# A change to a kernel

A Trainium2 kernel in raw Bass. Each change is traced through the code before it is run; then its result is given, and at the end why.

## The inputs

From the reference program:

~~~python
kernel_name = 'mk_flamingo_gated_d1_seqx_r4_eba8a0'
~~~

The reference program's inputs, by name, type and shape:

~~~text
x: float32 [2, 1024, 256]
ctx_1024: float32 [2, 77, 256]
g_xattn: float32 [1]
g_ffn: float32 [1]
L0_xattn_Wq: float32 [256, 256]
L0_xattn_bq: float32 [256]
L0_xattn_Wk: float32 [256, 256]
L0_xattn_bk: float32 [256]
L0_xattn_Wv: float32 [256, 256]
L0_xattn_bv: float32 [256]
L0_xattn_Wo: float32 [256, 256]
L0_xattn_bo: float32 [256]
L0_ffn_router_w: float32 [256, 8]
L0_ffn_w_in: float32 [8, 256, 256]
L0_ffn_b_in: float32 [8, 256]
L0_ffn_w_out: float32 [8, 256, 256]
L0_ffn_b_out: float32 [8, 256]
~~~

## The kernel

This version passes the check below. Parts that the changes do not touch are left out, as marked.

~~~python
from contextlib import ExitStack
import numpy as np
import concourse.bass as bass
from concourse import mybir
F32 = mybir.dt.float32
F32R = mybir.dt.float32r
F16 = mybir.dt.float16
I32 = mybir.dt.int32
U32 = mybir.dt.uint32
ALU = mybir.AluOpType
ACT = mybir.ActivationFunctionType
AX_X = mybir.AxisListType.X
P = 128
BATCH, SEQ, D = 2, 1024, 256
KV, NH, DH = 77, 16, 16
E, TOPK = 8, 2
TOK = BATCH * SEQ
TILES = TOK // P
BLK = 4
BLOCKS = TILES // BLK
BN = BLK * P
HH = NH // 2
HALF = HH * KV
CH = 5
XP = 3
REST = 2 * KV - P
PAD = 32 - REST
HT = TILES // BATCH
STAGES = [(0, 8), (8, 12), (12, 16)]
SIZE = [t1 - t0 for t0, t1 in STAGES]
GROUP = [0, 0, 1]
GT = [12, 4]
PAIRS = [GT[n] * P * TOPK for n in range(2)]
NT = [(PAIRS[n] - E) // P + E for n in range(2)]
JB = NT[0]
ALL = NT[0] + NT[1]
Q = TOPK * HT
SEGS = 3 * E
PACK = 8
WORDS = [-(-NT[n] // PACK) for n in range(2)]
LIST = WORDS[0] * PACK
XRING = 14
W = D + 1
XL = 8
HOLD = 15
REP = 12
YU = 5
YZ = 3
YC_AT = JB + 9
COMBINE_AT = JB + 7
YRING = 16
EPS = 1e-5
AFTER = {
# ... lines 54 to 92 left out
def empty_slots():
    t = np.zeros((NT[0] * P, W), np.float32)
    t[:, D] = PAIRS[0] + np.arange(NT[0] * P)
    return t
def build(nc, a, place):
    ctx = ExitStack()
    with ctx:
        early, late = ExitStack(), ExitStack()
        def sb(name, shape, dt, st=ctx):
            return st.enter_context(nc.sbuf_tensor(name, shape, dt))
        def sem(name):
            return ctx.enter_context(nc.semaphore(name))
# ... lines 105 to 117 left out
        zT_lo = sb("zT_lo", [P, 2, BN], F32R)
        c_sb = sb("c_sb", [P, 2, BN], F32)
        cT_hi = sb("cT_hi", [P, 2, BN], F32R)
        cT_lo = sb("cT_lo", [P, 2, BN], F32R)
# ... lines 122 to 157 left out
        def setup_view(n):
            at[0] += n
            return prob[:, at[0] - n:at[0]]
# ... lines 161 to 170 left out
        def mo(name, shape, dt):
            return sb(name, shape, dt, late)
# ... lines 173 to 215 left out
        def pair(name, n=2):
            return ctx.enter_context(nc.psum_tensor(name, [P, n, 512], F32))
        pG = pair("pG")
        pM = pair("pM")
        pA = pair("pA", 4)
        pS, pV = pA[:, 0:2, :], pA[:, 2:4, :]
        pL = [pG, pG, pM, pG]
        pR = [pG, pS, pG]
        slots = [nc.dram_tensor(f"slots{n}", [NT[n] * P, W], F32, kind="Internal").ap() for n in range(2)]
        y_rows = [nc.dram_tensor(f"y_rows{n}", [PAIRS[0] + NT[n] * P, D], F32, kind="Internal").ap()
                  for n in range(2)]
        s_x = [sem(f"s_x{b}") for b in range(BLOCKS)]
        s_ctx, s_wk, s_wv, s_cst, s_sel = sem("s_ctx"), sem("s_wk"), sem("s_wv"), sem("s_cst"), sem("s_sel")
        s_wq, s_wo, s_bias, s_brow, s_rw = sem("s_wq"), sem("s_wo"), sem("s_bias"), sem("s_brow"), sem("s_rw")
        s_stage = [sem("s_stage0"), sem("s_stage1")]
        s_bst = [sem("s_bst0"), sem("s_bst1")]
        s_fill = [sem(f"s_fill{n}") for n in range(BATCH)]
        s_first = [[sem(f"s_first{s}{h}") for h in range(2)] for s in range(len(STAGES))]
        s_second = [sem(f"s_second{s}") for s in range(len(STAGES))]
        pos_ready, row_ready, dst_ready = sem("pos_ready"), sem("row_ready"), sem("dst_ready")
        s_xl = [sem(f"s_xl{r}") for r in range(XL)]
        s_ys = [sem(f"s_ys{r}") for r in range(YRING)]
        s_yc = [sem(f"s_yc{t}") for t in range(GT[0] // 2)]
        s_out = sem("s_out")
        s_last, last_ready = [sem(f"s_last{t}") for t in range(GT[1])], sem("last_ready")
        dve_step, pool_step, act_step = sem("dve_step"), sem("pool_step"), sem("act_step")
        rep_ready, wq_h, wo_h, tg_ready = sem("rep_ready"), sem("wq_h"), sem("wo_h"), sem("tg_ready")
        wq_ready, wo_ready = sem("wq_ready"), sem("wo_ready")
        k_ps, kt_ready, v_ps, v_raw, v_ready, warm_ready = sem("k_ps"), sem("kt_ready"), sem("v_ps"), sem("v_raw"), sem("v_ready"), sem("warm_ready")
        kh_ready, kl_ready, k1_ready, ones_ready = sem("kh_ready"), sem("kl_ready"), sem("k1_ready"), sem("ones_ready")
        bo_ps, ob_ready, cst_ready, m_zero = sem("bo_ps"), sem("ob_ready"), sem("cst_ready"), sem("m_zero")
        bst_zero, bst_used, btab_ready, stage_used = sem("bst_zero"), sem("bst_used"), sem("btab_ready"), sem("stage_used")
        var1, var2, rstd1, rstd2 = sem("var1"), sem("var2"), sem("rstd1"), sem("rstd2")
        z_ready, zT_ps, z_hi, z_lo = sem("z_ready"), sem("zT_ps"), sem("z_hi"), sem("z_lo")
        q_ps, q_hi, q_lo = sem("q_ps"), sem("q_hi"), sem("q_lo")
        sm_ps, sm_red, mT_ps, m_ready = sem("sm_ps"), sem("sm_red"), sem("mT_ps"), sem("m_ready")
        s_ps, exp_done, pv_ps, normed = sem("s_ps"), sem("exp_done"), sem("pv_ps"), sem("normed")
        den_ps, c_hi, c_lo, o_ps = sem("den_ps"), sem("c_hi"), sem("c_lo"), sem("o_ps")
        x1_ready, z2_ready, z2T_ps, z2T_ready = sem("x1_ready"), sem("z2_ready"), sem("z2T_ps"), sem("z2T_ready")
        lg_ps, lg_ready = sem("lg_ps"), sem("lg_ready")
        dif_ready, e_ready, m_done, rank_ps = sem("dif_ready"), sem("e_ready"), sem("m_done"), sem("rank_ps")
        rank_taken = sem("rank_taken")
        ex_ready = sem("ex_ready")
        xT_ps, x_hi, x_lo = sem("xT_ps"), sem("x_hi"), sem("x_lo")
        h_ps, h_ready, hT_ps, h_hi, h_lo = sem("h_ps"), sem("h_ready"), sem("hT_ps"), sem("h_hi"), sem("h_lo")
        y_ps, y_ready, combined, out_ready = sem("y_ps"), sem("y_ready"), sem("combined"), sem("out_ready")
        def c(name):
            lo, hi = place[name]
            return cst[:, lo:hi]
        ident = c("ident")
        x_t = a["x"].rearrange("(b t p) d -> b p t d", p=P, t=BLK)
        out_t = a["out"].rearrange("(b t p) d -> b p t d", p=P, t=2)
        y_t = y_rows[0][0:PAIRS[0], :].rearrange("(k b t p) d -> k b p t d", p=P, t=2, k=TOPK)
        z2 = [z[:].rearrange("p (t w) -> p t w", w=W) for z in (z2a, z2b)]
        brow = z2a[0:1, 5 * W:5 * W + D]
        def y_of(k, u):
            if u == YU:
                return z2a[:, k * 2 * D:(k + 1) * 2 * D].rearrange("p (t d) -> p t d", t=2)
            if u >= YZ:
                return (cT_hi, cT_lo)[k][:, u - YZ, :].bitcast(F32).rearrange("p (t d) -> p t d", t=2)
            return yc[k][:, 2 * u:2 * u + 2, :]
        out_last = a["out"][GT[0] * P:TOK, :].rearrange("(t p) d -> t p d", p=P)
        def last_y(k, t):
            return yc[k][:, t, :]
        def z2_rows(b):
            return z2[b // 2][:, b % 2 * BLK:(b % 2 + 1) * BLK, 0:D]
        def xs(b):
            return x_sb[:, b * BLK:(b + 1) * BLK, :]
        def pz(b):
            return pG if b <= 1 else pM
        def m_slot(b, h):
            return (b + 1) % 2 if b else h
        def maxima(b, h):
            return b + 2 if b else h + 1
        def unit(blk, half):
            return (2 * blk + half) % 3
# ... lines 292 to 294 left out
            def two(w):
                return w.rearrange("(k p) n -> p k n", p=P)
# ... lines 297 to 329 left out
            def rows_sent(s):
                for h in range(2):
                    sp.wait_ge(s_first[s][h], 16 * (SIZE[s] // 2))
                sp.wait_ge(s_second[s], 16 * SIZE[s])
# ... lines 334 to 348 left out
            def outputs_there(n):
                for r in range(YRING):
                    sp.wait_ge(s_ys[r], 16 * len(range(r, (JB, ALL)[n], YRING)))
            def load_last(t):
                sp.dma_start(last_y(0, t), y_rows[1][t * P:(t + 1) * P, :]).then_inc(s_last[t], 16)
            def load_outputs(at):
                for k in range(TOPK):
                    sp.dma_start(y_of(k, at), y_t[k, at]).then_inc(s_yc[at], 16)
            def store(u):
                sp.wait_ge(out_ready, u + 1)
                sp.dma_start(out_t[u], x_sb[:, 2 * u:2 * u + 2, :]).then_inc(s_out, 16)
# ... lines 360 to 376 left out
        def _(pool):
            step = [0]
            def link(ins):
                step[0] += 1
                ins.then_inc(pool_step, 1)
                pool.wait_ge(pool_step, step[0])
            def inv_std(which, n, src, done):
                pool.wait_ge(src, n + 1)
                if which or n >= 3:
                    pool.wait_ge((z_ready, z2_ready)[which], n)
                link(nc.gpsimd.tensor_scalar(veps[:, which, :], mv[:, which, :, 1], EPS, None, ALU.add))
                link(nc.gpsimd.tensor_tensor(rstd[:, which, :], veps[:, which, :], half[:], ALU.pow))
                nc.gpsimd.tensor_tensor(nb[:, which, :], nm[:, which, :], rstd[:, which, :],
                                        ALU.mult).then_inc(done, 1)
            def split_weights(u0, u1):
                for u in range(u0, u1):
                    e, which = u // 2, u % 2
                    sl = slice(e * 2 * D, (e + 1) * 2 * D)
                    pool.wait_ge(s_stage[u % 2], 16 * (u // 2 + 1))
                    link(nc.gpsimd.tensor_copy(w_hi[which][:, sl], stage[:, u % 2, :]))
                    nc.gpsimd.tensor_tensor(w_lo[which][:, sl], stage[:, u % 2, :],
                                            w_hi[which][:, sl].bitcast(F32),
                                            ALU.subtract).then_inc(stage_used, 1)
# ... lines 400 to 403 left out
            def key_blocks(b, part, dst, done):
                for h in range(2):
                    nc.gpsimd.tensor_tensor(
                        dst[b][:, h, :].rearrange("p (h n) -> p h n", n=KV),
                        part[:, h, b * KV:(b + 1) * KV].unsqueeze(1).broadcast_to([P, HH, KV]),
                        c("mask_k").unsqueeze(2).broadcast_to([P, HH, KV]), ALU.mult).then_inc(done, 1)
            def key_columns(b, part, dst, done):
                for s, n, at in ((0, KV, 0), (1, P - KV, KV)):
                    nc.gpsimd.tensor_tensor(
                        dst[b][:, :, at:at + n], part[:, :, b * KV:b * KV + n],
                        c("parity")[:, s:s + 1].unsqueeze(1).broadcast_to([P, 2, n]), ALU.mult).then_inc(done, 1)
                for h in range(2):
                    nc.gpsimd.tensor_tensor(
                        dst[b][:, h, P:2 * P].rearrange("p (r c) -> p r c", c=32),
                        part[:, h, (b + 1) * KV - 32:(b + 1) * KV].unsqueeze(1).broadcast_to([P, 4, 32]),
                        c("mask_kr").rearrange("p (r c) -> p r c", c=32), ALU.mult).then_inc(done, 1)
            inv_std(0, 0, var1, rstd1)
            pool.wait_ge(wq_h, 1)
# ... lines 422 to 428 left out
            def value_block(n):
                b, part = n // 2, n % 2
                pool.wait_ge(v_raw, n + 1)
                size = (32, P)[part]
                parts = "p (a c) -> p a c"
                nc.gpsimd.tensor_tensor(
                    vb[:, b, part, :].rearrange(parts, c=size), vraw[:, n, :].rearrange(parts, c=size),
                    c(("mask_vm", "mask_vr")[part]).unsqueeze(1).broadcast_to([P, D // size, size]),
                    ALU.mult).then_inc(v_ready, 1)
            value_block(0)
            value_block(1)
# ... lines 440 to 461 left out
            def number_rows(s, k, h):
                t0, n = STAGES[s][0] % HT, SIZE[s] // 2
                pool.wait_ge(z2_ready, s + 2)
                if k:
                    pool.wait_ge(s_first[s][h], 16 * n)
                row = k * GT[GROUP[s]] + (0, 8, 0)[s] + h * n
                nc.gpsimd.tensor_copy(z2[int(s > 0)][:, t0 + h * n:t0 + (h + 1) * n, D:W],
                                      c("out_row")[:, row:row + n].unsqueeze(2)).then_inc(row_ready, 1)
            def send(s, k, t):
                q, h = k * SIZE[s] + t, 2 * t // SIZE[s]
                if q == 0:
                    pool.wait_ge(pos_ready, s + 1)
                    pool.wait_ge(s_fill[GROUP[s]], 16)
                if t % (SIZE[s] // 2) == 0:
                    pool.wait_ge(row_ready, 4 * s + 2 * k + h + 1)
                pool.indirect_dma_start(
                    out=slots[GROUP[s]], out_offset=bass.IndirectOffsetOnAxis(ap=pos_u[:, s, q:q + 1], axis=0),
                    in_=z2[int(s > 0)][:, STAGES[s][0] % HT + t, :], in_offset=None,
                ).then_inc(s_second[s] if k else s_first[s][h], 16)
            def scatter(j):
                pool.wait_ge(y_ready, j + 1)
                pool.wait_ge(dst_ready, j + 1)
                pool.indirect_dma_start(
                    out=y_rows[int(j >= JB)], out_offset=bass.IndirectOffsetOnAxis(ap=dst_i[:, j:j + 1], axis=0),
                    in_=y_sb[:, j % YRING, :], in_offset=None,
                ).then_inc(s_ys[j % YRING], 16)
            def send_stage(s):
                n = SIZE[s] // 2
                number_rows(s, 0, 0)
                number_rows(s, 0, 1)
                for t in range(SIZE[s]):
                    send(s, 0, t)
                    if s == 0 and t == 4:
                        inv_std(1, 2, var2, rstd2)
                for h in range(2):
                    number_rows(s, 1, h)
                    for t in range(h * n, (h + 1) * n):
                        send(s, 1, t)
# ... lines 500 to 506 left out
            for i in range(TOPK * SIZE[2]):
                k, t = i // SIZE[2], i % SIZE[2]
                if k and t % 2 == 0:
                    number_rows(2, 1, t // 2)
                send(2, k, t)
# ... lines 512 to 515 left out
        def _(act):
            act.wait_ge(s_ctx, 16)
            ctx4 = ctxT.rearrange("p k (b n) -> p k b n", b=BATCH)
            for k in range(2):
                nc.scalar.activation(ctx_rep[:, k, :, 0:KV], ctx4[:, k, :, :], ACT.Copy)
                nc.scalar.activation(ctx_rep[:, k, :, KV:P], ctx4[:, k, :, 0:P - KV], ACT.Copy)
                for b in range(BATCH):
                    last = nc.scalar.activation(ctx_rep[:, k, b, P:2 * P].rearrange("p (r c) -> p r c", c=32),
                                                ctx4[:, k, b, KV - 32:KV].unsqueeze(1).broadcast_to([P, 4, 32]),
                                                ACT.Copy)
            last.then_inc(rep_ready, 1)
            act.wait_ge(s_wq, 16)
            nc.scalar.activation(wq_hi[:].rearrange("p k n -> p (k n)"), stage[:, 0, :], ACT.Copy).then_inc(wq_h, 1)
            def split_z(b):
                act.wait_ge(zT_ps, 2 * b + 2)
                if b >= 1:
                    act.wait_ge(q_ps, 2 * b)
                for k in range(2):
                    nc.scalar.activation(zT_hi[:, k, :], pz(b)[:, k, :], ACT.Copy).then_inc(z_hi, 1)
            def split_q(b, h):
                act.wait_ge(q_ps, 2 * b + h + 1)
                if 2 * b + h >= 3:
                    act.wait_ge(s_ps, XP * (2 * b + h - 2))
                nc.scalar.activation(qT_hi[:, unit(b, h), :], pG[:, h, :], ACT.Identity,
                                     bias=bcol[:, h:h + 1]).then_inc(q_hi, 1)
            def negate_max(b, h):
                act.wait_ge(mT_ps, maxima(b, h))
                src = pG if b == 0 and h == 0 else pM
                nc.scalar.activation(m_sb[:, m_slot(b, h), :], src[:, 0, :], ACT.Copy,
                                     scale=-1.0).then_inc(m_ready, 1)
            def exp(b, s):
                h, t = s // XP, s % XP
                act.wait_ge(s_ps, 2 * XP * b + s + 1)
                if b >= 1 and t == 0:
                    act.wait_ge(pv_ps, 2 * (b - 1) + h + 1)
                at = (h * CH + 2 * t) * BN
                n = 1 if t == 2 else 2
                banks = pA[:, 2 * t % 4:2 * t % 4 + n, :]
                nc.scalar.activation(prob[:, at:at + n * BN].rearrange("p (a n) -> p a n", n=BN), banks,
                                     ACT.Exp).then_inc(exp_done, 1)
            def split_c(b):
                act.wait_ge(normed, 2 * (b + 1))
                if b >= 1:
                    act.wait_ge(o_ps, b)
                nc.scalar.activation(cT_hi[:], c_sb[:], ACT.Copy).then_inc(c_hi, 1)
            def copy_z2(b):
                act.wait_ge(z2T_ps, b + 1)
                if b >= 1:
                    act.wait_ge(lg_ps, b)
                nc.scalar.activation(z2T[:], pL[b][:], ACT.Copy).then_inc(z2T_ready, 1)
            def scaled(which, src, dst, done):
                for i in range(BLK):
                    last = nc.scalar.activation(dst[:, i, :], src[:, i, :], ACT.Identity, bias=nb[:, which, i:i + 1],
                                                scale=rstd[:, which, i:i + 1])
                last.then_inc(done, 1)
            def norm1(b):
                act.wait_ge(rstd1, b + 1)
                act.wait_ge(zT_ps, 2 * b)
                scaled(0, xs(b), z_sb, z_ready)
            def norm2(b):
                act.wait_ge(rstd2, b + 1)
                if b == 0:
                    act.wait_ge(bst_used, 2)
                    act.wait_ge(ob_ready, 1)
                elif b == 2:
                    act.wait_ge(q_ps, 2 * BLOCKS)
                    act.wait_ge(zT_ps, 2 * BLOCKS)
                    act.wait_ge(s_ps, XP * BLOCKS)
                scaled(1, xs(b), z2_rows(b), z2_ready)
            def router_exp(n):
                act.wait_ge(dif_ready, n + 1)
                t0 = n * GT[0]
                g = gd[:, t0:t0 + GT[n], :]
                nc.scalar.activation(g, g, ACT.Exp).then_inc(e_ready, 1)
            def take_v(n):
                act.wait_ge(v_ps, n + 1)
                nc.scalar.activation(vraw[:, n, :], pV[:, n % 2, 0:D], ACT.Copy).then_inc(v_raw, 1)
            act.wait_ge(s_bias, 16)
            split_z(0)
            take_v(0)
            take_v(1)
            split_q(0, 0)
            split_q(0, 1)
            act.wait_ge(s_sel, 16)
            nc.scalar.activation(sel[:].rearrange("p h n -> p (h n)"), sel_f, ACT.Copy).then_inc(cst_ready, 1)
            take_v(2)
            take_v(3)
            negate_max(0, 0)
            nc.scalar.activation(tri16[:, 0, :], c("tri"), ACT.Copy)
            nc.scalar.activation(ones_a[:], c("ones_a"), ACT.Copy)
            nc.scalar.activation(ones_b[:], c("ones_b"), ACT.Copy).then_inc(ones_ready, 1)
            act.wait_ge(s_wo, 16)
            nc.scalar.activation(wo_hi[:].rearrange("p k n -> p (k n)"), stage[:, 1, :], ACT.Copy).then_inc(wo_h, 1)
            act.wait_ge(s_brow, 32)
            nc.scalar.activation(tg[:], gates_in[:], ACT.Tanh).then_inc(tg_ready, 1)
            act.wait_ge(v_ps, 4)
            act.wait_ge(cst_ready, 1)
            for b in range(3):
                if b:
                    split_c(b - 1)
                exp(b, 0)
                exp(b, 1)
                split_z(b + 1)
                exp(b, 2)
                if b < 2:
                    act.dma_start(slots[b], a["empty"][0:NT[b] * P, :]).then_inc(s_fill[b], 16)
                if b == 0:
                    negate_max(0, 1)
                split_q(b + 1, 0)
                if b:
                    norm2(b - 1)
                else:
                    act.wait_ge(v_ready, 4)
                exp(b, 3)
                split_q(b + 1, 1)
                if b == 0:
                    act.wait_ge(k1_ready, 10)
                exp(b, 4)
                exp(b, 5)
                if b:
                    copy_z2(b - 1)
                if b < 2:
                    norm1(b + 2)
                negate_max(b + 1, 1)
            split_c(2)
            for s in range(3):
                exp(3, s)
            for s in range(3, 6):
                exp(3, s)
            norm2(2)
            split_c(3)
            copy_z2(2)
            def x_high(j):
                act.wait_ge(xT_ps, j + 1)
                if j >= 2:
                    act.wait_ge(h_ps, j - 1)
                nc.scalar.activation(xT_hi[:, j % 2, :], pS[:, 0, 0:D], ACT.Copy).then_inc(x_hi, 1)
            def gelu(j):
                act.wait_ge(h_ps, j + 1)
                if j >= 2:
                    act.wait_ge(hT_ps, j - 1)
                nc.scalar.activation(h_sb[:, j % 2, :], pM[:, j % 2, 0:D],
                                     ACT.Gelu_apprx_tanh).then_inc(h_ready, 1)
            def h_high(j):
                act.wait_ge(hT_ps, j + 1)
                if j >= 2:
                    act.wait_ge(y_ps, j - 1)
                nc.scalar.activation(hT_hi[:, j % 2, :], pS[:, 1, 0:D], ACT.Copy).then_inc(h_hi, 1)
            def take_y(j):
                act.wait_ge(y_ps, j + 1)
                if j >= YRING:
                    act.wait_ge(s_ys[j % YRING], 16 * (j // YRING))
                nc.scalar.activation(y_sb[:, j % YRING, :], pV[:, j % 2, 0:D], ACT.Copy).then_inc(y_ready, 1)
            def last_norm(i):
                if i == 0:
                    act.wait_ge(rstd2, BLOCKS)
                ins = nc.scalar.activation(z2_rows(3)[:, i, :], xs(3)[:, i, :], ACT.Identity,
                                           bias=nb[:, 1, i:i + 1], scale=rstd[:, 1, i:i + 1])
                if i == BLK - 1:
                    ins.then_inc(z2_ready, 1)
# ... lines 676 to 701 left out
        def _(dve):
            step = [0]
            def link(ins):
                step[0] += 1
                ins.then_inc(dve_step, 1)
                dve.wait_ge(dve_step, step[0])
            def stats(which, src, done):
                for i in range(BLK):
                    last = nc.vector.bn_stats(st6[:, which, i, :], src[:, i, :])
                link(last)
                for i in range(BLK):
                    last = nc.vector.bn_aggr(mv[:, which, i, :], st6[:, which, i, :])
                link(last)
                nc.vector.tensor_scalar(nm[:, which, :], mv[:, which, :, 0], -1.0, None, ALU.mult).then_inc(done, 1)
            def stats1(b):
                dve.wait_ge(s_x[b], 16)
                if b >= 1:
                    dve.wait_ge(rstd1, b)
                stats(0, xs(b), var1)
            def norm1(b):
                dve.wait_ge(rstd1, b + 1)
                if b >= 1:
                    dve.wait_ge(zT_ps, 2 * b)
                for i in range(BLK):
                    last = nc.vector.tensor_scalar(z_sb[:, i, :], xs(b)[:, i, :], mv[:, 0, i, 0:1],
                                                   rstd[:, 0, i:i + 1], ALU.subtract, ALU.mult)
                last.then_inc(z_ready, 1)
            def split_z(b):
                for k in range(2):
                    dve.wait_ge(z_hi, 2 * b + k + 1)
                    nc.vector.tensor_tensor(zT_lo[:, k, :], pz(b)[:, k, :], zT_hi[:, k, :].bitcast(F32),
                                            ALU.subtract).then_inc(z_lo, 1)
            def split_q(b, h):
                dve.wait_ge(q_hi, 2 * b + h + 1)
                u = unit(b, h)
                nc.vector.scalar_tensor_tensor(out=qT_lo[:, u, :], in0=pG[:, h, :], scalar=bcol[:, h:h + 1],
                                               in1=qT_hi[:, u, :].bitcast(F32), op0=ALU.add,
                                               op1=ALU.subtract).then_inc(q_lo, 1)
            def reduce_max(b, h, i):
                n = 8 * b + 4 * h + i
                if n == 0:
                    dve.wait_ge(m_zero, 2)
                elif i == 0 and (b == 0 or h == 0):
                    dve.wait_ge(mT_ps, b + 1)
                dst = mx[:, i, :].rearrange("p (r c) -> p r c", c=32)
                for g in range(2):
                    dve.wait_ge(sm_ps, 2 * n + g + 1)
                    nc.vector.tensor_reduce(dst[:, 2 * g:2 * g + 2, 2 * h:2 * h + 2],
                                            pM[:, g, 0:4 * KV].rearrange("p (r s n) -> p r s n", s=2, n=KV),
                                            AX_X, ALU.max).then_inc(sm_red, 1)
            def refine(b, h):
                dve.wait_ge(den_ps, 2 * b + h + 1)
                if b >= 1 and h == 0:
                    dve.wait_ge(c_hi, b)
                link(nc.vector.reciprocal(c_sb[:, h, :], pA[:, 3, :]))
            def normalise_attention(b, h):
                n = 2 * b + h
                dve.wait_ge(pv_ps, n + 1)
                nc.vector.tensor_tensor(c_sb[:, h, :], pA[:, 2, :], c_sb[:, h, :], ALU.mult).then_inc(normed, 1)
            def split_c(b):
                dve.wait_ge(c_hi, b + 1)
                if b >= 1:
                    dve.wait_ge(o_ps, b)
                nc.vector.tensor_tensor(cT_lo[:], c_sb[:], cT_hi[:].bitcast(F32), ALU.subtract).then_inc(c_lo, 1)
            def residual(b):
                if b == 0:
                    dve.wait_ge(tg_ready, 1)
                dve.wait_ge(o_ps, b + 1)
                x4 = xs(b).rearrange("p (a t) d -> p a (t d)", a=2)
                nc.vector.scalar_tensor_tensor(out=x4, in0=pG[:], scalar=tg[:, 0:1], in1=x4,
                                               op0=ALU.mult, op1=ALU.add).then_inc(x1_ready, 1)
            def residual_part(b, a):
                if a == 0:
                    dve.wait_ge(o_ps, b + 1)
                x4 = xs(b).rearrange("p (a t) d -> p a (t d)", a=2)
                ins = nc.vector.scalar_tensor_tensor(out=x4[:, a, :], in0=pG[:, a, :], scalar=tg[:, 0:1],
                                                     in1=x4[:, a, :], op0=ALU.mult, op1=ALU.add)
                if a == 1:
                    ins.then_inc(x1_ready, 1)
            def stats2_part(b, a):
                if a == 0:
                    dve.wait_ge(x1_ready, b + 1)
                    dve.wait_ge(rstd2, b)
                for i in (2 * a, 2 * a + 1):
                    last = nc.vector.bn_stats(st6[:, 1, i, :], xs(b)[:, i, :])
                link(last)
                for i in (2 * a, 2 * a + 1):
                    last = nc.vector.bn_aggr(mv[:, 1, i, :], st6[:, 1, i, :])
                link(last)
                if a == 1:
                    nc.vector.tensor_scalar(nm[:, 1, :], mv[:, 1, :, 0], -1.0, None, ALU.mult).then_inc(var2, 1)
            def stats2(b):
                dve.wait_ge(x1_ready, b + 1)
                if b >= 1:
                    dve.wait_ge(rstd2, b)
                stats(1, xs(b), var2)
            def take_logits(b):
                dve.wait_ge(lg_ps, b + 1)
                got = pL[b][:, 0, 0:BLK * REP * E].rearrange("p (t c) -> p t c", c=REP * E)
                nc.vector.tensor_copy(lg[:, b * BLK:(b + 1) * BLK, :], got[:, :, 0:E]).then_inc(lg_ready, 1)
# ... lines 802 to 805 left out
            for h in range(2):
                dve.wait_ge(k_ps, h + 1)
                last = nc.vector.tensor_scalar(kT[:, h, :], pS[:, h, 0:2 * KV], bcol[:, 2 + h:3 + h],
                                               DH ** -0.5, ALU.add, ALU.mult)
            link(last)
            link(nc.vector.tensor_copy(kT_hi[:].bitcast(F32R), kT[:]))
# ... lines 812 to 814 left out
            for h in range(2):
                nc.vector.tensor_tensor(
                    kb_hi[0][:, h, :].rearrange("p (h n) -> p h n", n=KV),
                    kT_hi[:, h, 0:KV].unsqueeze(1).broadcast_to([P, HH, KV]),
                    c("mask_k").unsqueeze(2).broadcast_to([P, HH, KV]), ALU.mult).then_inc(kh_ready, 1)
            stats1(1)
            split_q(0, 0)
# ... lines 822 to 826 left out
            def output_bias():
# ... lines 828 to 833 left out
                dve.wait_ge(s_brow, 32)
                link(nc.vector.tensor_tensor(brow[0:1, :], pG[0:1, 0, 0:D], brow[0:1, :], ALU.add))
                dve.wait_ge(m_zero, 1)
                link(nc.vector.tensor_copy(obias[0:1, :], brow[0:1, :]))
                nc.vector.tensor_tensor(obias[64:65, :], brow[0:1, :], obias[0:1, :].bitcast(F32),
                                        ALU.subtract).then_inc(ob_ready, 1)
            def over_e(t, n):
                return t[:, 0:SIZE[n]].unsqueeze(2).broadcast_to([P, SIZE[n], E])
            def e8(n):
                return c("iota_e8").unsqueeze(1).broadcast_to([P, SIZE[n], E])
            def by_e(t, n):
                return t[:, 0:E * SIZE[n]].rearrange("p (e t) -> p e t", e=E)
            def choose(n, k):
# ... lines 847 to 853 left out
                link(nc.vector.tensor_tensor(t_, from_, over, ALU.is_equal))
                link(nc.vector.tensor_tensor(t_, t_, e8(n), ALU.mult))
                link(nc.vector.tensor_reduce(red1[:, 0:s], t_, AX_X, ALU.min))
                link(nc.vector.tensor_tensor(hot, e8(n), over_e(red1, n), ALU.is_equal))
                if k == 0:
                    link(nc.vector.scalar_tensor_tensor(out=pr[:, 0:s, :], in0=hot, scalar=-3.0e38, in1=from_,
                                                        op0=ALU.mult, op1=ALU.add))
                else:
                    nc.vector.tensor_tensor(m16[:, 0:s, :], m1[:, 0:s, :], hot, ALU.add).then_inc(m_done, 1)
            def gates_start(n):
                t0, t1 = n * GT[0], n * GT[0] + GT[n]
                nc.vector.tensor_tensor(gd[:, t0:t1, 0:E], lg[:, t0:t1, :],
                                        topl[:, 0, t0:t1].unsqueeze(2).broadcast_to([P, GT[n], E]), ALU.subtract)
                link(nc.vector.tensor_tensor(gd[:, t0:t1, E], topl[:, 1, t0:t1], topl[:, 0, t0:t1], ALU.subtract))
                nc.vector.tensor_copy(gsum[:, t0:t1], topl[:, 0, t0:t1]).then_inc(dif_ready, 1)
            def gates_end(n):
                t0, t1 = n * GT[0], n * GT[0] + GT[n]
                dve.wait_ge(e_ready, n + 1)
                link(nc.vector.tensor_reduce(gsum[:, t0:t1], gd[:, t0:t1, 0:E], AX_X, ALU.add))
                link(nc.vector.reciprocal(ptop[:, 0, t0:t1], gsum[:, t0:t1]))
                link(nc.vector.tensor_scalar(ptop[:, 0, t0:t1], ptop[:, 0, t0:t1], tg[:, 1:2], None, ALU.mult))
                link(nc.vector.tensor_tensor(ptop[:, 1, t0:t1], ptop[:, 0, t0:t1], gd[:, t0:t1, E], ALU.mult))
            def count(n):
                s = SIZE[n]
                ps = pR[n][:, 1, :]
                dve.wait_ge(rank_ps, n + 1)
                nc.vector.tensor_copy(rk[:, 0:s, :], ps[:, 0:s * E].rearrange("p (t e) -> p t e", e=E))
                nc.vector.tensor_copy(by_e(cnt, n), ps[:, s * E:2 * s * E].rearrange("p (t e) -> p e t", e=E)
                                      ).then_inc(rank_taken, 1)
                dve.wait_ge(rank_taken, n + 1)
                link(nc.vector.tensor_tensor_scan(inc[:, 0:E * s], c(f"not_first_{s}"), cnt[:, 0:E * s], 0.0,
                                                  ALU.mult, ALU.add))
                nc.vector.tensor_tensor(base[:, 0:E * s], inc[:, 0:E * s], cnt[:, 0:E * s], ALU.subtract)
                return by_e(inc, n)[:, :, s - 1]
            def ceil_tiles(src, to):
                link(nc.vector.tensor_scalar(nt_i[:, to:to + E], src, float(P - 1), None, ALU.add))
                link(nc.vector.tensor_scalar(nt_s[:, to:to + E], nt_i[:, to:to + E], 7, None, ALU.logical_shift_right))
                link(nc.vector.tensor_copy(nt[:, to:to + E], nt_s[:, to:to + E]))
            def segments(upto):
                link(nc.vector.tensor_tensor_scan(ends[:, 0:upto], c("ones_s")[:, 0:upto], seg[:, 0:upto], 0.0,
                                                  ALU.mult, ALU.add))
                link(nc.vector.tensor_tensor(starts[:, 0:upto], ends[:, 0:upto], seg[:, 0:upto], ALU.subtract))
            def count_first():
                got = count(0)
                nc.vector.tensor_copy(total[:], got)
                nc.vector.tensor_copy(nt_i[:, 0:E], got)
                link(nc.vector.tensor_scalar(nt_i[:, E:2 * E], got, float(P - 1), None, ALU.add))
                link(nc.vector.tensor_scalar(nt_s[:], nt_i[:], 7, None, ALU.logical_shift_right))
                link(nc.vector.tensor_copy(nt[:], nt_s[:]))
                nc.vector.tensor_copy(seg[:, 0:E], nt[:, 0:E])
                link(nc.vector.tensor_tensor(seg[:, E:2 * E], nt[:, E:2 * E], nt[:, 0:E], ALU.subtract))
                segments(2 * E)
                nc.vector.tensor_scalar(limit[:], ends[:, 0:2 * E], float(P), None, ALU.mult)
                link(nc.vector.tensor_tensor(lead[:], starts[:, E:2 * E], nt[:, 0:E], ALU.subtract))
                link(nc.vector.scalar_tensor_tensor(out=up[:], in0=lead[:], scalar=float(P), in1=total[:],
                                                    op0=ALU.mult, op1=ALU.add))
            def count_second():
                link(nc.vector.tensor_tensor(tot2[:], total[:], count(1), ALU.add))
                ceil_tiles(tot2[:], 0)
                link(nc.vector.tensor_tensor(seg[:, 2 * E:SEGS], nt[:, 0:E], nt[:, E:2 * E], ALU.subtract))
                segments(SEGS)
            def count_third():
                ceil_tiles(count(2), 0)
                nc.vector.tensor_copy(seg[:, 0:E], nt[:, 0:E])
                link(nc.vector.tensor_copy(nt[:, E:2 * E], nt[:, 0:E]))
                segments(E)
            def place_pairs(n):
# ... lines 921 to 923 left out
                if n == 1:
                    link(nc.vector.tensor_tensor(b_, up[:].unsqueeze(2).broadcast_to([P, E, s]), b_, ALU.add))
                else:
                    link(nc.vector.scalar_tensor_tensor(out=b_, in0=starts[:, 0:E].unsqueeze(2).broadcast_to([P, E, s]),
                                                        scalar=float(P), in1=b_, op0=ALU.mult, op1=ALU.add))
                if n < 2:
                    nc.vector.tensor_tensor(jump[:], starts[:, (n + 1) * E:(n + 2) * E], ends[:, n * E:(n + 1) * E],
                                            ALU.subtract)
                link(nc.vector.tensor_tensor(p_, rk[:, 0:s, :], b_.rearrange("p e t -> p t e"), ALU.add))
                if n < 2:
                    over = [P, s, E]
                    link(nc.vector.tensor_tensor(g_, p_, limit[:, n * E:(n + 1) * E].unsqueeze(1).broadcast_to(over),
                                                 ALU.is_ge))
                    link(nc.vector.scalar_tensor_tensor(out=g_, in0=g_, scalar=float(P),
                                                        in1=jump[:].unsqueeze(1).broadcast_to(over),
                                                        op0=ALU.mult, op1=ALU.mult))
                    link(nc.vector.tensor_tensor(p_, p_, g_, ALU.add))
                for k, hot in enumerate((m1, m2)):
# ... lines 942 to 1016 left out
            def x_low(j):
                dve.wait_ge(x_hi, j + 1)
                nc.vector.tensor_tensor(xT_lo[:, j % 2, :], pS[:, 0, 0:D], xT_hi[:, j % 2, :].bitcast(F32),
                                        ALU.subtract).then_inc(x_lo, 1)
                nc.vector.tensor_copy(dst_i[:, j:j + 1], xg[:, j % XRING, D:W]).then_inc(dst_ready, 1)
            def h_low(j):
                dve.wait_ge(h_hi, j + 1)
                nc.vector.tensor_tensor(hT_lo[:, j % 2, :], pS[:, 1, 0:D], hT_hi[:, j % 2, :].bitcast(F32),
                                        ALU.subtract).then_inc(h_lo, 1)
            def combine(u, k):
                if k == 0:
                    dve.wait_ge(s_yc[u], 16 * TOPK)
                else:
                    dve.wait_ge(combined, u + 1)
                for t in (2 * u, 2 * u + 1):
                    last = nc.vector.scalar_tensor_tensor(
                        out=x_sb[:, t, :], in0=y_of(k, u)[:, t - 2 * u, :], scalar=ptop[:, k, t:t + 1],
                        in1=x_sb[:, t, :], op0=ALU.mult, op1=ALU.add)
                last.then_inc((combined, out_ready)[k], 1)
# ... lines 1036 to 1071 left out
            for i in range(GT[1]):
# ... lines 1073 to 1076 left out
                nc.vector.scalar_tensor_tensor(out=x_sb[:, t, :], in0=last_y(1, i), scalar=ptop[:, 1, t:t + 1],
                                               in1=x_sb[:, t, :], op0=ALU.mult, op1=ALU.add).then_inc(last_ready, 1)
        @block.tensor
        def _(pe):
            def product(out, pairs, extra=None):
                for n, (l, r) in enumerate(pairs):
                    last = nc.tensor.matmul(out, l, r, start=(n == 0), stop=(n == len(pairs) - 1))
                return last
# ... lines 1085 to 1101 left out
            def keep_busy(out, w, n):
                for _ in range(n):
                    nc.tensor.matmul(out, w[:, 0:P], w[:, 0:BN], start=True, stop=True)
            wq_flat = wq_hi[:].rearrange("p k n -> p (k n)")
            def transpose_z(b):
                pe.wait_ge(z_ready, b + 1)
                if b == 0:
                    pe.wait_ge(s_cst, 16)
                else:
                    pe.wait_ge(m_ready, maxima(b - 1, 0))
                for k in range(2):
                    for i in range(BLK):
                        last = nc.tensor.transpose(pz(b)[:, k, i * P:(i + 1) * P],
                                                   z_sb[:, i, k * P:(k + 1) * P], ident)
                    last.then_inc(zT_ps, 1)
            def make_q(b, h):
                pe.wait_ge(z_lo, 2 * b + 2)
                if b == 0:
                    pe.wait_ge(wq_ready, 1)
                elif b >= 2:
                    pe.wait_ge(x1_ready, b - 1)
                cols = slice(h * P, (h + 1) * P)
                product(pG[:, h, :], [(w[:, k, cols], z[:, k, :]) for k in range(2) for w, z in
                                      ((wq_hi, zT_hi), (wq_hi, zT_lo), (wq_lo, zT_hi))]).then_inc(q_ps, 1)
# ... lines 1126 to 1141 left out
            def transpose_max(b, h):
                pe.wait_ge(sm_red, 16 * b + 8 * (h + 1))
                dst = pM
                if b == 0 and h == 0:
                    pe.wait_ge(q_lo, 2)
                    dst = pG
                for i in range(BLK):
                    last = nc.tensor.transpose(dst[:, 0, i * P:(i + 1) * P], mx[:, i, :], ident)
                last.then_inc(mT_ps, 1)
            def score_terms(b, h):
                u, kb = unit(b, h), b // 2
                return [(kc_hi[kb][:, h, :], qT_hi[:, u, :]), (kc_hi[kb][:, h, :], qT_lo[:, u, :]),
                        (kc_lo[kb][:, h, :], qT_hi[:, u, :]), (sel[:, h, :], m_sb[:, m_slot(b, h), :])]
            def scores(b, h):
# ... lines 1156 to 1162 left out
                else:
                    pe.wait_ge(exp_done, XP * n)
                    pe.wait_ge(normed, n)
                terms = score_terms(b, h)
                for t, (left, right) in enumerate(terms):
# ... lines 1168 to 1173 left out
            def scores_rest(b, h):
                pe.wait_ge(exp_done, XP * (2 * b + h) + 1)
                product(pA[:, 0, :], [(left[:, P:2 * P], right) for left, right in score_terms(b, h)]).then_inc(s_ps, 1)
            def denominators(b, h):
                pe.wait_ge(exp_done, XP * (2 * b + h) + 2)
                for q in range(4):
                    nc.tensor.matmul(pA[32 * q:32 * q + 32, 3, :], c("mask_vm"), chunk(h, q),
                                     start=True, stop=False, tile_position=(0, 32 * q))
            def denominators_rest(b, h):
                pe.wait_ge(exp_done, XP * (2 * b + h + 1))
                nc.tensor.matmul(pA[:, 3, :], c("mask_vr"), chunk(h, 4), start=False, stop=True).then_inc(den_ps, 1)
            def values(b, h):
                if b == 0 and h == 0:
                    pe.wait_ge(v_ready, 4)
                for q in range(4):
                    at = h * P + 32 * q
                    nc.tensor.matmul(pA[32 * q:32 * q + 32, 2, :], vb[:, b // 2, 0, at:at + 32], chunk(h, q),
                                     start=True, stop=False, tile_position=(0, 32 * q))
            def values_rest(b, h):
                nc.tensor.matmul(pA[:, 2, :], vb[:, b // 2, 1, h * P:(h + 1) * P], chunk(h, 4),
                                 start=False, stop=True).then_inc(pv_ps, 1)
            def chunk(h, q):
                return prob[:, (h * CH + q) * BN:(h * CH + q + 1) * BN]
            def project(b):
                pe.wait_ge(c_lo, b + 1)
                if b == 0:
                    pe.wait_ge(ob_ready, 1)
# ... lines 1201 to 1208 left out
                for i in range(BLK):
                    t = slice(i * P, (i + 1) * P)
                    last = product(pG[:, i // 2, (i % 2) * D:(i % 2 + 1) * D],
                                   [(z[:, k, t], w[:, k, :]) for k in range(2) for z, w in
                                    ((cT_hi, wo_hi), (cT_hi, wo_lo), (cT_lo, wo_hi))]
                                   + [(ones_a[:], obias[:])])
                last.then_inc(o_ps, 1)
            def transpose_z2(b):
                pe.wait_ge(z2_ready, b + 1)
# ... lines 1218 to 1228 left out
            def logits(b):
                pe.wait_ge(z2T_ready, b + 1)
                if b == 0:
                    pe.wait_ge(s_rw, 16)
                for i in range(BLK):
                    last = product(pL[b][:, 0, i * REP * E:(i + 1) * REP * E].rearrange("p (r e) -> p r e", e=E),
                                   [(z2T[:, k, i * P:(i + 1) * P],
                                     rw[:, k, :].unsqueeze(1).broadcast_to([P, REP, E])) for k in range(2)])
                last.then_inc(lg_ps, 1)
            def ranks(n):
                pe.wait_ge(m_done, n + 1)
                if n == 0:
                    pe.wait_ge(lg_ready, 2)
                if n == 1:
                    pe.wait_ge(exp_done, 2 * XP * BLOCKS)
                w = SIZE[n] * E
                m = m16[:, 0:SIZE[n], :].rearrange("p t e -> p (t e)")
                nc.tensor.matmul(pR[n][:, 1, 0:w], tri16[:, 0, :], m, start=True, stop=True)
                nc.tensor.matmul(pR[n][:, 1, w:2 * w], tri16[:, 1, :], m, start=True,
                                 stop=True).then_inc(rank_ps, 1)
            def make_v(n):
                b, part = n // 2, n % 2
                if n == 0:
                    pe.wait_ge(rep_ready, 1)
                    pe.wait_ge(s_wv, 16)
                if n >= 2:
                    pe.wait_ge(v_raw, n - 1)
                product(pV[:, n % 2, 0:D], [(ctx_rep[:, kk, b, part * P:(part + 1) * P], wv_sb[:, kk, :])
                                            for kk in range(2)]).then_inc(v_ps, 1)
# ... lines 1258 to 1271 left out
            def output_bias():
                pe.wait_ge(s_wo, 16)
                pe.wait_ge(s_bias, 16)
                pe.wait_ge(q_lo, 4)
                product(pG[0:1, 0, 0:D], [(bcol[:, 4 + k:5 + k], stage[:, 1, k * D:(k + 1) * D])
                                          for k in range(2)]).then_inc(bo_ps, 1)
# ... lines 1278 to 1338 left out
            def transpose_x(j):
                pe.wait_ge(s_xl[j % XL], 16 * (j // XL + 1))
                if j >= 1:
                    pe.wait_ge(x_lo, j)
                else:
                    pe.wait_ge(exp_done, 2 * XP * BLOCKS)
                for k in range(2):
                    last = nc.tensor.transpose(pS[:, 0, k * P:(k + 1) * P],
                                               xg[:, j % XRING, k * P:(k + 1) * P], ident)
                last.then_inc(xT_ps, 1)
            def layer(out, hi, lo, w, e, ones):
                pairs = [(ones[:], btab[:, bass.ds(e * D, D)])]
                for k in range(2):
                    w_h = w_hi[w][:, bass.ds(e * 2 * D + k * D, D)]
                    w_l = w_lo[w][:, bass.ds(e * 2 * D + k * D, D)]
                    cols = slice(k * P, (k + 1) * P)
                    pairs += [(hi[:, cols], w_h), (lo[:, cols], w_h), (hi[:, cols], w_l)]
                return product(out, pairs)
            def first(j, e):
                pe.wait_ge(x_lo, j + 1)
                if j == 0:
                    pe.wait_ge(lg_ready, 3)
                if j >= 2:
                    pe.wait_ge(h_ready, j - 1)
                layer(pM[:, j % 2, 0:D], xT_hi[:, j % 2, :], xT_lo[:, j % 2, :], 0, e,
                      ones_a).then_inc(h_ps, 1)
            def transpose_h(j):
                pe.wait_ge(h_ready, j + 1)
                if j == 0:
                    pe.wait_ge(rank_taken, 2)
                if j == 1:
                    keep_busy(pM[:, 1, :], w_hi[0], 4)
                if j >= 1:
                    pe.wait_ge(h_lo, j)
                for k in range(2):
                    last = nc.tensor.transpose(pS[:, 1, k * P:(k + 1) * P],
                                               h_sb[:, j % 2, k * P:(k + 1) * P], ident)
                last.then_inc(hT_ps, 1)
            def second(j, e):
                pe.wait_ge(h_lo, j + 1)
                if j >= 2:
                    pe.wait_ge(y_ready, j - 1)
                if j == 0:
                    pe.wait_ge(normed, 2 * BLOCKS)
                layer(pV[:, j % 2, 0:D], hT_hi[:, j % 2, :], hT_lo[:, j % 2, :], 1, e,
                      ones_b).then_inc(y_ps, 1)
# ... lines 1385 to 1413 left out
def kernel(**inputs):
    import concourse.bacc as _bacc
    from concourse.bass_utils import run_bass_kernel_spmd as _run
    def rows(name, *shape):
        return np.ascontiguousarray(np.asarray(inputs[name]).reshape(shape))
    def turned(name):
        return np.ascontiguousarray(np.asarray(inputs[name]).T)
    const, place = constants()
    g = [np.asarray(inputs[n]).reshape(1, 1) for n in ("g_xattn", "g_ffn")]
    arrays = {
# ... lines 1424 to 1430 left out
        "gates": np.ascontiguousarray(np.tile(np.concatenate(g, 1), (P, 1))),
# ... lines 1432 to 1437 left out
    aps = {n: nc.dram_tensor(f"in_{n}", v.shape, mybir.dt.from_np(v.dtype), kind="ExternalInput").ap()
           for n, v in arrays.items()}
    aps["out"] = nc.dram_tensor("out_0", (TOK, D), F32, kind="ExternalOutput").ap()
# ... lines 1441 to 1444 left out
~~~

## The check

Each version is built for the chip and then run in the instruction-level simulator with its race detector on. The run must end, and the outputs must be finite and agree with the reference within bounds. A version can fail by a data race, a semaphore race, a deadlock, NaN or inf, wrong values, a read of memory that it has not written, or a refusal by the build. The simulator fills memory that was never written with NaN and refuses most reads of bytes that still belong to an earlier tile. The race detector takes semaphore waits and drains, with what follows from them, as order. Queue order serves between TensorE's matmuls and transposes, except in the row-tile case below; on another engine it does not order a compute instruction's write after an earlier compute instruction's read, whatever the distance. It also counts as data races, when nothing orders them, two engines on one PSUM bank and 32-partition quadrant, reads included; two matmuls from different row tiles of one tiling mode into one bank and quadrant; and two Pool instructions in which different Q7 cores both read or both write the same 16 partitions, the cores being counted from each operand's start partition. A wait on an engine's compute instruction covers its earlier compute instructions. Most reads of SBUF or PSUM bytes last written under another tensor's name are refused, padding included.

## Change 1, to the kernel above

~~~diff
--- before.py
+++ after.py
@@ -250,7 +250,7 @@
         q_ps, q_hi, q_lo = sem("q_ps"), sem("q_hi"), sem("q_lo")
         sm_ps, sm_red, mT_ps, m_ready = sem("sm_ps"), sem("sm_red"), sem("mT_ps"), sem("m_ready")
         s_ps, exp_done, pv_ps, normed = sem("s_ps"), sem("exp_done"), sem("pv_ps"), sem("normed")
-        den_ps, c_hi, c_lo, o_ps = sem("den_ps"), sem("c_hi"), sem("c_lo"), sem("o_ps")
+        den_ps, r_ready, c_hi, c_lo, o_ps = sem("den_ps"), sem("r_ready"), sem("c_hi"), sem("c_lo"), sem("o_ps")
         x1_ready, z2_ready, z2T_ps, z2T_ready = sem("x1_ready"), sem("z2_ready"), sem("z2T_ps"), sem("z2T_ready")
         lg_ps, lg_ready = sem("lg_ps"), sem("lg_ready")
         dif_ready, e_ready, m_done, rank_ps = sem("dif_ready"), sem("e_ready"), sem("m_done"), sem("rank_ps")
@@ -543,6 +543,13 @@
                 src = pG if b == 0 and h == 0 else pM
                 nc.scalar.activation(m_sb[:, m_slot(b, h), :], src[:, 0, :], ACT.Copy,
                                      scale=-1.0).then_inc(m_ready, 1)
+            def invert(b, h):
+                act.wait_ge(den_ps, 2 * b + h + 1)
+                if h == 0 and b >= 1:
+                    act.wait_ge(c_lo, b)
+                nc.scalar.activation(c_sb[:, h, :], pA[:, 3, :], ACT.Ln).then_inc(act_step, 1)
+                act.wait_ge(act_step, 2 * b + h + 1)
+                nc.scalar.activation(c_sb[:, h, :], c_sb[:, h, :], ACT.Exp, scale=-1.0).then_inc(r_ready, 1)
             def exp(b, s):
                 h, t = s // XP, s % XP
                 act.wait_ge(s_ps, 2 * XP * b + s + 1)
@@ -619,6 +626,7 @@
                 exp(b, 2)
                 if b < 2:
                     act.dma_start(slots[b], a["empty"][0:NT[b] * P, :]).then_inc(s_fill[b], 16)
+                invert(b, 0)
                 if b == 0:
                     negate_max(0, 1)
                 split_q(b + 1, 0)
@@ -634,14 +642,17 @@
                 exp(b, 5)
                 if b:
                     copy_z2(b - 1)
+                invert(b, 1)
                 if b < 2:
                     norm1(b + 2)
                 negate_max(b + 1, 1)
             split_c(2)
             for s in range(3):
                 exp(3, s)
+            invert(3, 0)
             for s in range(3, 6):
                 exp(3, s)
+            invert(3, 1)
             norm2(2)
             split_c(3)
             copy_z2(2)
@@ -750,14 +761,15 @@
                                             pM[:, g, 0:4 * KV].rearrange("p (r s n) -> p r s n", s=2, n=KV),
                                             AX_X, ALU.max).then_inc(sm_red, 1)
             def refine(b, h):
-                dve.wait_ge(den_ps, 2 * b + h + 1)
-                if b >= 1 and h == 0:
-                    dve.wait_ge(c_hi, b)
-                link(nc.vector.reciprocal(c_sb[:, h, :], pA[:, 3, :]))
+                dve.wait_ge(r_ready, 2 * b + h + 1)
+                link(nc.vector.tensor_tensor(pA[:, 3, :], pA[:, 3, :], c_sb[:, h, :], ALU.mult))
+                link(nc.vector.scalar_tensor_tensor(out=c_sb[:, h, :], in0=pA[:, 3, :], scalar=-2.0,
+                                                    in1=c_sb[:, h, :], op0=ALU.add, op1=ALU.mult))
             def normalise_attention(b, h):
                 n = 2 * b + h
                 dve.wait_ge(pv_ps, n + 1)
-                nc.vector.tensor_tensor(c_sb[:, h, :], pA[:, 2, :], c_sb[:, h, :], ALU.mult).then_inc(normed, 1)
+                nc.vector.scalar_tensor_tensor(out=c_sb[:, h, :], in0=pA[:, 2, :], scalar=-1.0, in1=c_sb[:, h, :],
+                                               op0=ALU.mult, op1=ALU.mult).then_inc(normed, 1)
             def split_c(b):
                 dve.wait_ge(c_hi, b + 1)
                 if b >= 1:
~~~

### Trace

1. The diff, hunk by hunk.
 - Semaphores: adds `r_ready` beside `den_ps`.
 - ACT `invert(b, h)`: waits `den_ps`, waits `c_lo` for h = 0 and b >= 1, takes Ln of bank `pA[:, 3, :]` into `c_sb[:, h, :]`, steps `act_step`, takes Exp with scale -1 in place, increments `r_ready`.
 - ACT loop: `invert(b, 0)` after `exp(b, 2)` and the empty-slot DMA.
 - ACT loop: `invert(b, 1)` after `exp(b, 5)` and `copy_z2(b - 1)`. The tail places `invert(3, 0)` and `invert(3, 1)` likewise.
 - DVE `refine`: waits `r_ready` in place of `den_ps` and `c_hi`; writes `pA[:, 3, :]` in place, then `c_sb[:, h, :]`.
 - DVE `normalise_attention`: the multiply also applies -1.

2. Algebra. With d the denominator and r about 1/d, Ln then Exp(-x) gives r. The first DVE product is d·r. The second is (d·r - 2)·r = -r(2 - d·r), the negative of a Newton step. Normalising computes (pv · -1) · (-r') = pv·r'. With d = 10 and r = 0.1001: d·r = 1.001, times -0.999 gives -0.0999999. The signs agree and the error is squared. The Trainium skill, on activation LUTs, puts Exp at up to about 165 ULP; squaring leaves that negligible.

3. Could Ln see zero or a negative value? The old code took `reciprocal` of the same 128 rows, so a zero would already have given inf. `denominators` fills partitions 32q to 32q+31 for q = 0..3, and `denominators_rest` covers all 128. The terms are outputs of Exp, scaled by masks whose values are in the unprinted `constants`. The printed use as softmax denominators gives positive sums with no new domain problem.

4. Read after write on ACT. Ln writes `c_sb[:, h, :]` with `.then_inc(act_step, 1)`; then `act.wait_ge(act_step, 2 * b + h + 1)`. Calls in order are (0,0), (0,1), (1,0), (1,1), (2,0), (2,1), (3,0), (3,1), so the waits are 1, 2, ..., 8 and the counts match. `act_step` was declared already and no printed line uses it. Lines 676 to 701 of the ACT block are unseen, and nothing printed suggests an increment there.

5. Write after read on `c_sb`. Take b = 1, h = 0. Earlier readers are ACT `split_c(0)` and DVE `split_c(0)`. DVE `split_c(0)` waits `c_hi` 1 and increments `c_lo` to 1. `invert(1, 0)` waits `c_lo` 1, which covers the DVE read directly and the ACT read through `c_hi`. The earlier write by `normalise_attention` is covered by `normed` in ACT `split_c(0)`. For h = 1 no `c_lo` wait is written; `invert(1, 1)` comes later on the same sequencer, past that same wait, and both DVE and ACT `split_c` read whole `c_sb` in one instruction. For b = 3 the wait is `c_lo` 3, from `split_c(2)`. At b = 0 there is no earlier printed reader.

6. The removed waits. `refine` lost `den_ps` and `c_hi`. `r_ready` at 2b+h+1 follows `invert`, which waited `den_ps` at the same number, and ACT's earlier `split_c(b-1)` read is covered by a later ACT instruction. `r_ready` increments run 1..8 from one engine, in the order of the waits.

7. Bank 3. PE writes it in `denominators`, ending in `den_ps`. ACT reads it after `den_ps`. DVE writes and reads it after `r_ready`, which covers the Ln read. Could PE write the bank again during this? The printed part of `scores` waits `normed` n with n = 2b+h: scores(0,1) waits 1, scores(3,1) waits 7. `normed` n follows the linked refine operations. After attention, `second(0)` waits `normed` 8 before writing `pV`. `values` and `values_rest` touch bank 2 only, and `scores_rest` bank 0. ACT exp of banks 2 and 3 needs a later `s_ps`. The PSUM rule is by bank and quadrant, so ACT or DVE on bank 3 beside PE on bank 2 is clean.

8. PSUM operand legality. `tensor_tensor` has one PSUM input and an fp32 PSUM output; `scalar_tensor_tensor` has one PSUM input and one SBUF input. The skill's PSUM page limits DVE to one PSUM tensor input and 4-byte writes, and both hold. DVE writes leave `has_written` alone, and the next group at bank 3 is restarted by `start=True` in `denominators`. All operands start at partition 0. In-place use is element for element, and the link separates the two DVE operations.

9. Is a cycle made by ACT now blocking on `den_ps`? `denominators_rest(b, 0)` needs `exp_done` 6b+3, supplied by `exp(b, 2)`, which precedes `invert(b, 0)`. `denominators_rest(b, 1)` needs 6b+6, supplied by `exp(b, 5)`, before `invert(b, 1)`. Numbers for b = 0: 3 and 6; for b = 3: 21 and 24. ACT used to run `negate_max(0, 1)`, `split_q(b+1, 0)` and `norm2(b-1)` without this block. A cycle requires PE to place something that needs these ahead of `denominators_rest(b, 0)`. The PE main order (lines 1278 to 1338) is unseen. `scores(0, 1)` needs m_ready 2, but it also needs `normed` 1, so it follows the denominators. `transpose_z(1)` needs only m_ready 1. `make_q(b+1, 0)` needs `split_z(b+1)`, which is before the invert.

10. The `c_lo` wait. `c_lo` b comes from DVE `split_c(b-1)`, which needs `c_hi` b from the head of ACT iteration b, and o_ps b-1. The old `refine(b, 0)` overwrote `c_sb`, so `split_c(b-1)` must already stand before it on DVE. `project(b-1)` and `residual(b-1)` follow it, and make_q(b+1) requires that residual through `x1_ready`. Nothing printed on this chain needs an ACT instruction after `invert(b, 0)`.

11. The second block. `invert(b, 1)` precedes `norm1(b+2)` and `negate_max(b+1, 1)`. Those feed `transpose_z(b+2)`, whose result ACT takes only in iteration b+1, after exp(b+1, 1). A cycle would need it ahead of `denominators_rest(b, 1)`. `copy_z2(b-1)` stays ahead of the invert.

12. Resources. Listing the printed semaphores gives about 142 with the new one, under the 256 on the core, of which some are reserved. No SBUF is added. Ln and Exp switch tables at most, a cost in time.

13. Weighing. The bytes, the counts and the signs close. The riskiest new access is ACT's write of `c_sb[:, 0, :]` against DVE's `split_c` read, closed by `act.wait_ge(c_lo, b)`. The in-place write of bank 3 is closed by `normed` before the next scores. What remains is mainly the unseen PE and DVE orders, where a deadlock could arise. The forecast is a pass.

Verdict before the run: it passes the check (chance of passing: 83 in 100).

### Result

The version passed the check.

## Why change 1 passed

A near version deadlocked:

~~~text
DeadlockException: Deadlock detected!
simulate(): machine quiescent with 52 timeline(s) still parked — deadlock:
  core 0 I-1036: parked on SemWait { wait: SyncWait { sync_type: semaphore, id: 214, ant_name: Some("den_ps"), wait_mode: sem_ge_imm, wait_value: Some(7), wait_reg: None }, receive_overhead_ns: 4 }
  core 0 I-113: parked on SemWait { wait: SyncWait { sync_type: semaphore, id: 210, ant_name: Some("s_ps"), wait_mode: sem_ge_imm, wait_value: Some(24), wait_reg: None }, receive_overhead_ns: 0 }
[cut]
~~~

From that version to this one:

~~~diff
--- before.py
+++ after.py
@@ -650,8 +650,8 @@
             for s in range(3):
                 exp(3, s)
-                invert(3, 0)
+            invert(3, 0)
             for s in range(3, 6):
                 exp(3, s)
-                invert(3, 1)
+            invert(3, 1)
             norm2(2)
             split_c(3)
~~~

The easiest place to break is where ScalarE now blocks on the denominators. `invert(b, h)` opens with `act.wait_ge(den_ps, 2 * b + h + 1)`. TensorE raises `den_ps` in `denominators_rest` only after `pe.wait_ge(exp_done, XP * (2 * b + h + 1))`, so all three `exp` calls of that half must stand ahead of it on the ScalarE stream.

For b = 3, h = 0 that means `exp_done` 21, which `exp(3, 2)` supplies. In this version `invert(3, 0)` follows the loop `for s in range(3)`, and `invert(3, 1)` follows the loop that brings the count to 24.

In the near version both calls sat inside the loops. After `exp(3, 0)` the count is 19, while `denominators(3, 0)` waits for 20 and its rest for 21. ScalarE waits for `den_ps` 7 = 2·3 + 0 + 1, exactly the value at I-1036. The wait on `s_ps` 24 at I-113 is not that of `exp(3, 5)`, the only printed wait with that value: that one stands behind the parked `den_ps` wait on ScalarE's own stream. It must stand on another engine, in lines left out.

The rule comes from the code and the message: a wait must not precede, on its own stream, the instruction that leads to its increment.

The overwrite of `c_sb` is ordered by `act.wait_ge(c_lo, b)`, and the in-place product in bank 3 by `r_ready` before it and `normed` after it.

On a chip. No chip run of this version is shown, and a pass in the simulator leaves that open.

The trace in hindsight. Step 9 decided it: it matched `exp_done` 6b+3 and 6b+6 with the `exp` calls ahead of each `invert`, giving 21 and 24 for b = 3.

One statement there is false. "`transpose_z(1)` needs only m_ready 1" leaves out `pe.wait_ge(z_ready, b + 1)`, which is `z_ready` 2. Step 8 also names the wrong next group in bank 3: before the next `denominators`, the next half's scores are written there, since `exp` reads them through banks 2 and 3. The lines that write them are partly left out.

Steps 7, 9, 10 and 11 leaned on left-out lines: the definition of n in `scores`, its `m_ready` wait, and the main orders of TensorE and VectorE. Step 3 leaned on the masks in `constants`, and step 4 on no further use of `act_step` in the left-out ScalarE lines.

The pass settles for the simulator that the left-out orders form no cycle and that Ln met no harmful value.

To carry over. When one engine takes over a step that waits on another engine's result, count the increments its own stream must already have issued at that exact line, loop indentation and the unrolled last block included.
